# Start-up of the layer-0 phase: merged weight loads, reordered constant fills and square roots, early table load and PE warm-up

A Trainium2 kernel in raw Bass, reviewed for correctness before it was run.

## The reference

~~~python
import numpy as np
import jax
import jax.numpy as jnp
def _softmax(x, axis=-1):
    return jax.nn.softmax(x, axis=axis)
def _gelu(x):
    return jax.nn.gelu(x, approximate=True)
def _silu(x):
    return jax.nn.silu(x)
def _sigmoid(x):
    return jax.nn.sigmoid(x)
def _layernorm(x, axis=-1, eps=1e-5):
    m = jnp.mean(x, axis=axis, keepdims=True)
    v = jnp.var(x, axis=axis, keepdims=True)
    return (x - m) / jnp.sqrt(v + eps)
def _scatter_add(tgt, idx, src, axis=0):
    return tgt.at[idx].add(src)
def _segment_sum(src, seg, n):
    return jax.ops.segment_sum(src, seg, n)
kernel_name = 'mk_conv_seq_d2_conv_nchw64_685f7f'
def setup_inputs(seed: int = 0):
    np.random.seed(seed)
    _w = jnp.asarray
    def _rec_inputs():
        import jax
        import jax.numpy as jnp
        _gk = jax.random.key(seed)
        x = -0.0002023 + 1 * jax.random.normal(jax.random.fold_in(_gk, 1), (32, 64, 56, 56), jnp.float32)
        return x
    x = _rec_inputs()
    def _L0_conv_setup():
        import jax, jax.numpy as jnp
        import numpy as np
        G = 8
        CPG = 8
        C = G * CPG
        OC2 = CPG * (CPG + 1) // 2
        OC3 = CPG * (CPG + 1) * (CPG + 2) // 6
        CONV3_SCALE = 0.1
        _I2, _J2 = np.triu_indices(CPG)
        _T3 = np.array([(i, j, k) for i in range(CPG) for j in range(i, CPG) for k in range(j, CPG)], dtype=np.int32)
        _I3, _J3, _K3 = (_T3[:, 0], _T3[:, 1], _T3[:, 2])
        key = jax.random.key(seed)
        ks = jax.random.split(key, 5)
        B, H, W = (32, 56, 56)
        inp = jax.random.normal(ks[0], (B, C, H, W), dtype=jnp.float32)
        W2 = jax.random.normal(ks[1], (G, CPG, OC2), dtype=jnp.float32) * (1.0 / np.sqrt(OC2))
        b2 = jax.random.normal(ks[2], (C,), dtype=jnp.float32) * 0.01
        W3 = jax.random.normal(ks[3], (G, CPG, OC3), dtype=jnp.float32) * (1.0 / np.sqrt(OC3))
        b3 = jax.random.normal(ks[4], (C,), dtype=jnp.float32) * 0.01
        beta2 = jnp.ones((1, C, 1, 1), dtype=jnp.float32)
        beta3 = jnp.ones((1, C, 1, 1), dtype=jnp.float32)
        return {'inp': inp, 'W2': W2, 'b2': b2, 'W3': W3, 'b3': b3, 'beta2': beta2, 'beta3': beta3}
    _L0_conv_all = _L0_conv_setup()
    _L0_conv_in = {k: v for k, v in _L0_conv_all.items() if k in ('W2', 'b2', 'W3', 'b3', 'beta2', 'beta3', )}
    del _L0_conv_all
    def _L1_conv_setup():
        import jax, jax.numpy as jnp
        import numpy as np
        N, C, H, W = (8, 64, 56, 56)
        NL_C = 0.5
        EPS = 1e-05
        def _bn(x, gamma, beta, mean, var):
            inv = jax.lax.rsqrt(var + EPS)
            return (x - mean[:, None, None]) * (inv * gamma)[:, None, None] + beta[:, None, None]
        key = jax.random.key(seed)
        ks = jax.random.split(key, 11)
        l = jax.random.normal(ks[0], (N, C, H, W), jnp.float32)
        w_inside = jax.random.normal(ks[1], (C, C, 1, 1), jnp.float32) * 0.1
        gamma1 = jax.random.normal(ks[2], (C,), jnp.float32)
        beta1 = jax.random.normal(ks[3], (C,), jnp.float32)
        mean1 = jax.random.normal(ks[4], (C,), jnp.float32)
        var1 = jax.random.uniform(ks[5], (C,), jnp.float32, 0.5, 1.5)
        w_dw = jax.random.normal(ks[6], (C, 1, 3, 3), jnp.float32) * 0.1
        gamma2 = jax.random.normal(ks[7], (C,), jnp.float32)
        beta2 = jax.random.normal(ks[8], (C,), jnp.float32)
        mean2 = jax.random.normal(ks[9], (C,), jnp.float32)
        var2 = jax.random.uniform(ks[10], (C,), jnp.float32, 0.5, 1.5)
        return dict(l=l, w_inside=w_inside, gamma1=gamma1, beta1=beta1, mean1=mean1, var1=var1, w_dw=w_dw, gamma2=gamma2, beta2=beta2, mean2=mean2, var2=var2)
    _L1_conv_all = _L1_conv_setup()
    _L1_conv_in = {k: v for k, v in _L1_conv_all.items() if k in ('w_inside', 'gamma1', 'beta1', 'mean1', 'var1', 'w_dw', 'gamma2', 'beta2', 'mean2', 'var2', )}
    del _L1_conv_all
    return {
        "x": x,
        "L0_conv_W2": _L0_conv_in["W2"],
        "L0_conv_b2": _L0_conv_in["b2"],
        "L0_conv_W3": _L0_conv_in["W3"],
        "L0_conv_b3": _L0_conv_in["b3"],
        "L0_conv_beta2": _L0_conv_in["beta2"],
        "L0_conv_beta3": _L0_conv_in["beta3"],
        "L1_conv_w_inside": _L1_conv_in["w_inside"],
        "L1_conv_gamma1": _L1_conv_in["gamma1"],
        "L1_conv_beta1": _L1_conv_in["beta1"],
        "L1_conv_mean1": _L1_conv_in["mean1"],
        "L1_conv_var1": _L1_conv_in["var1"],
        "L1_conv_w_dw": _L1_conv_in["w_dw"],
        "L1_conv_gamma2": _L1_conv_in["gamma2"],
        "L1_conv_beta2": _L1_conv_in["beta2"],
        "L1_conv_mean2": _L1_conv_in["mean2"],
        "L1_conv_var2": _L1_conv_in["var2"],
    }
def reference(x, L0_conv_W2, L0_conv_b2, L0_conv_W3, L0_conv_b3, L0_conv_beta2, L0_conv_beta3, L1_conv_w_inside, L1_conv_gamma1, L1_conv_beta1, L1_conv_mean1, L1_conv_var1, L1_conv_w_dw, L1_conv_gamma2, L1_conv_beta2, L1_conv_mean2, L1_conv_var2):
    import jax
    import jax.numpy as jnp
    def _L0_conv_ref(inp, W2, b2, W3, b3, beta2, beta3):
        import jax, jax.numpy as jnp
        import numpy as np
        G = 8
        CPG = 8
        C = G * CPG
        OC2 = CPG * (CPG + 1) // 2
        OC3 = CPG * (CPG + 1) * (CPG + 2) // 6
        CONV3_SCALE = 0.1
        _I2, _J2 = np.triu_indices(CPG)
        _T3 = np.array([(i, j, k) for i in range(CPG) for j in range(i, CPG) for k in range(j, CPG)], dtype=np.int32)
        _I3, _J3, _K3 = (_T3[:, 0], _T3[:, 1], _T3[:, 2])
        B, Ch, H, Wd = inp.shape
        x = inp.reshape(B, G, CPG, H, Wd)
        p2 = x[:, :, _I2] * x[:, :, _J2]
        y2 = jnp.einsum('bgihw,goi->bgohw', p2, W2).reshape(B, Ch, H, Wd) + b2[None, :, None, None]
        p3 = x[:, :, _I3] * x[:, :, _J3] * x[:, :, _K3]
        y3 = jnp.einsum('bgihw,goi->bgohw', p3, W3).reshape(B, Ch, H, Wd) + b3[None, :, None, None]
        return inp + y2 * beta2 + y3 * beta3 * CONV3_SCALE
    def _L1_conv_ref(l, w_inside, gamma1, beta1, mean1, var1, w_dw, gamma2, beta2, mean2, var2):
        import jax, jax.numpy as jnp
        import numpy as np
        N, C, H, W = (8, 64, 56, 56)
        NL_C = 0.5
        EPS = 1e-05
        def _bn(x, gamma, beta, mean, var):
            inv = jax.lax.rsqrt(var + EPS)
            return (x - mean[:, None, None]) * (inv * gamma)[:, None, None] + beta[:, None, None]
        n, n_in, h, w = l.shape
        c_red = int(NL_C * n_in)
        g = jax.lax.conv_general_dilated(l, w_inside, (1, 1), 'VALID', dimension_numbers=('NCHW', 'OIHW', 'NCHW'))
        g = jnp.clip(_bn(g, gamma1, beta1, mean1, var1), 0.0, 6.0)
        theta = l[:, :c_red]
        f = jnp.einsum('niab,nicd->nabcd', theta, theta)
        f = jax.nn.softmax(f.reshape(n, h * w, h, w), axis=1)
        f = jax.nn.softmax(f.reshape(n, h * w, h * w), axis=2)
        f = f.reshape(n, h, w, h, w)
        out = jnp.einsum('nabcd,nicd->niab', f, g)
        out = out / h * w
        out = jax.lax.conv_general_dilated(out, w_dw, (1, 1), ((1, 1), (1, 1)), dimension_numbers=('NCHW', 'OIHW', 'NCHW'), feature_group_count=n_in)
        out = _bn(out, gamma2, beta2, mean2, var2)
        return out + l
    def _gn(v, G=32, eps=1e-5):
        B_, C_, H_, W_ = v.shape
        g = v.reshape(B_, G, C_ // G, H_, W_)
        m = jnp.mean(g, axis=(2, 3, 4), keepdims=True)
        s = jnp.var(g, axis=(2, 3, 4), keepdims=True)
        return ((g - m) / jnp.sqrt(s + eps)).reshape(v.shape)
    def _ln_c(v, eps=1e-6):
        m = jnp.mean(v, axis=1, keepdims=True)
        s = jnp.var(v, axis=1, keepdims=True)
        return (v - m) / jnp.sqrt(s + eps)
    def _ln_t(v, eps=1e-5):
        m = jnp.mean(v, axis=-1, keepdims=True)
        s = jnp.var(v, axis=-1, keepdims=True)
        return (v - m) / jnp.sqrt(s + eps)
    def _to_tokens(v):
        B_, C_, H_, W_ = v.shape
        return v.reshape(B_, C_, H_ * W_).transpose(0, 2, 1)
    def _from_tokens(t, like):
        B_, C_, H_, W_ = like.shape
        return t.transpose(0, 2, 1).reshape(B_, C_, H_, W_)
    x = _L0_conv_ref(x, L0_conv_W2, L0_conv_b2, L0_conv_W3, L0_conv_b3, L0_conv_beta2, L0_conv_beta3)
    x = _L1_conv_ref(x, L1_conv_w_inside, L1_conv_gamma1, L1_conv_beta1, L1_conv_mean1, L1_conv_var1, L1_conv_w_dw, L1_conv_gamma2, L1_conv_beta2, L1_conv_mean2, L1_conv_var2)
    return x
_drawn_inputs = setup_inputs
def setup_inputs(seed=0):
    import zlib
    import numpy as np
    out = dict(_drawn_inputs(seed))
    spreads = {'L0_conv_beta2': (1.0, 0.2), 'L0_conv_beta3': (1.0, 0.6)}
    factors = {'L0_conv_b2': 8.0,
     'L0_conv_b3': 54.061,
     'L1_conv_var1': 184.369,
     'L1_conv_w_inside': 13.028,
     'L1_conv_mean1': 8.694}
    for name, (base, spread) in spreads.items():
        noise = np.random.default_rng([zlib.crc32(name.encode()), seed]).standard_normal(out[name].shape)
        drawn = base * np.exp(spread * noise) if base else spread * noise
        out[name] = jnp.asarray(drawn.astype(out[name].dtype))
    for name, factor in factors.items():
        out[name] = (out[name] * factor).astype(out[name].dtype)
    return out
~~~

## The kernel before

This version passed the check below.

Parts that the change does not touch are left out, as marked.

~~~python
from contextlib import ExitStack
import numpy as np
import concourse.bass as bass
import concourse.mybir as mybir
F32 = mybir.dt.float32
F32R = mybir.dt.float32r
ALU = mybir.AluOpType
ACT = mybir.ActivationFunctionType
AX = mybir.AxisListType
C, H, W = 64, 56, 56
HW = H * W
G, CPG = 8, 8
EPS = 1e-5
CH = 512
NX = 3
EARLY = 8
SPLIT_LATE = 9
FOLD_AT = 24
FIRST = (slice(0, CH), slice(CH, 3 * CH), slice(3 * CH, HW))
def pieces(u):
    c = CH * u
    n, lo = divmod(c, HW)
    hi = min(lo + CH, HW)
    first = [(n, lo, hi, 0)]
    return first if hi - lo == CH else first + [(n + 1, 0, CH - hi + lo, hi - lo)]
def pieces_to(u):
# ... lines 27 to 31 left out
NT = 25
HALF_KEYS = 24
PAIR = 2 * NT - 1
QC = 392
SC = 448
CT = HW // SC
NP = 3
SPARE = 1.6
WARM_FROM, WARM_SHARE, WARM_EACH = 400, 0.85, 175
GROUPS = [range(a, b) for a, b in ((0, 4), (4, 8), (8, 12), (12, 16), (16, 19), (19, 22), (22, 25))]
LAST_GROUPS = GROUPS[:-1] + [range(22, 24), range(24, 25)]
BATCHES = [range(0, 7), range(7, 13), range(13, 19), range(19, 25)]
RING = 10
HALF = 1536
POOL_OF = (2, 2, 2, 2, 2, 1, 0)
POOLED = [t for g, (r, m) in enumerate(zip(GROUPS, POOL_OF)) for t in (r[:m] if g else r[1:1 + m])]
POOLED_IN = 5
LAT = 60
HALO_LAST = (3, 4, 5, 6, 7, 8, 0, 1, 2)
LAST_ORDER = (3, 0, 2, 1)
TOP = 16
BELOW = ((16, 22), (22, 28))
HELPED = (6, 7, 8)
ZW = 400
SUM = -1
# ... lines 57 to 67 left out
def piece(m):
    s, c = divmod(m, NP)
    cuts = ((0, 3, 6, 7), (0, 2, 5, 7), (0, 1, 4, 7))[s % 3]
    k, bank = divmod(CT * s + cuts[c], 3)
    return s, cuts[c], cuts[c + 1], k, bank
def chunks(k, total):
    return [divmod(i, CT) for i in range(3 * k, min(3 * k + 3, CT * total))]
# ... lines 75 to 92 left out
def plan(n_img):
# ... lines 94 to 118 left out
    while n_a < 2 * total or main or cur is not None or n_ev < len(fills) or adds or conv:
# ... lines 120 to 194 left out
        elif best_p == now:
# ... lines 196 to 205 left out
            else:
# ... lines 207 to 213 left out
                at += 1
                if at == len(f.units):
                    ended[cur] = (3 * n_s - 1) // CT
                    if f.kind == "z" and f.j == 1:
# ... lines 218 to 254 left out
def layer0(nc, ctx, memory, a, x, yd, hld, n_img):
    def sb(name, shape, dt=F32):
        return memory.enter_context(nc.sbuf_tensor("l0_" + name, shape, dt))
    def sem(name):
        return ctx.enter_context(nc.semaphore("l0_" + name))
    X2 = [sb(f"X2{i}", [128, HW]) for i in range(NX)]
    XH = [sb(f"XH{i}", [128, CH], F32R) for i in range(2)]
    XX = [sb(f"XX{i}", [128, CH], F32R) for i in range(4)]
    P2 = [sb(f"P2{i}", [128, 2, CH]) for i in range(3)]
    XB = [sb(f"XB{i}", [128, 4, CH]) for i in range(3)]
    U = [sb(f"U{i}", [128, 4, CH]) for i in range(3)]
    self_ = sb("self", [128, 3, 128])
    sel = sb("sel", [128, 3, 128], F32R)
    R = sb("R", [128, 32])
    vec = sb("vec", [128, 3])
    Mm = sb("Mm", [128, 128])
    W3 = sb("W3", [128, 2, 128])
    W2 = sb("W2", [128, 2, 128])
    W1 = sb("W1", [128, 2, 128])
    WT = sb("WT", [128, 2, 128])
    be3 = sb("be3", [128, 2, 128])
    be2 = sb("be2", [128, 2, 128])
    bias = sb("bias", [128, 4])
    bt = sb("bt", [128, 2])
    YO = [sb(f"YO{i}", [128, HW]) for i in range(2)]
    TH = sb("TH", [128, HW // 4])
    HO = [sb(f"HO{i}", [128, HW // 4], F32R) for i in range(2)]
    LO = [sb(f"LO{i}", [128, HW // 4], F32R) for i in range(2)]
    SEL = memory.enter_context(nc.psum_tensor("l0_SEL", [128, 2, 2, 512], F32))
    TY = [memory.enter_context(nc.psum_tensor(f"l0_TY{i}", [128, 512], F32)) for i in range(4)]
    s_vec = sem("vec")
    s_sel = sem("sel")
    s_w3 = sem("w3")
    s_w2 = sem("w2")
    s_mm = sem("mm")
    s_b = sem("b")
    s_l0 = [sem(f"lfirst{i}") for i in range(2)]
# ... lines 292 to 295 left out
    v_sel = sem("vsel")
    v_w = sem("vw")
    v_b = sem("vb")
    v_wt = sem("vwt")
    p_w = sem("pw")
    p_sel = sem("psel")
    p_t = sem("pt")
    p_y = sem("py")
    a_s = sem("as")
    g_m = sem("gm")
    g_x = sem("gx")
    g_h = sem("gh")
    v_t = sem("vt")
    NU = HW * n_img // CH
    def t_use(u, j):
        return 4 * u + j + max(0, u - 1)
    def y_use(u):
        return 4 * min(u + 2, NU) + u
    def stored(e):
# ... lines 315 to 323 left out
    def sync(e, early, small):
# ... lines 325 to 333 left out
                c = 32 * (b // 2)
                e.dma_start(X2[0][32 * b:32 * b + 32, w], x[0, c:c + 32, w]).then_inc(s_l0[part] if part < 2 else s_ld[0], 16)
        def split_out(n):
            e.wait_ge(g_h, 2 * n + 2)
            for part, t in enumerate((HO[n % 2], LO[n % 2])):
                for j in range(4):
                    w = slice(HW // 4 * j, HW // 4 * (j + 1))
                    e.dma_start(hld[n, part, :, w], t[32 * j:32 * j + 32, :].bitcast(F32)).then_inc(s_hl[n % 2], 16)
        load_first(0)
        for k in range(2):
            e.dma_start(be3[64 * k:64 * k + 64, :, :].rearrange("p m c -> p (m c)"),
                        a["be3"][k].partition_broadcast(64)).then_inc(s_w3, 16)
        e.dma_start(W3[:, :, :], a["W3"]).then_inc(s_w3, 16)
        e.dma_start(W2[:, :, :], a["W2"]).then_inc(s_w2, 16)
        load_first(1)
        for dst, src in ((bias[:, :], a["bias"]), (R[:, :], a["R"])):
            e.dma_start(dst, src).then_inc(s_b, 16)
        load_first(2)
        small()
        for n in range(1, min(NX, n_img)):
            load(n)
        for n in range(n_img):
            if n + NX < n_img:
# ... lines 357 to 367 left out
            if n >= 1:
                split_out(n - 1)
            if EARLY <= n < EARLY + 2 * len(early) and (n - EARLY) % 2 == 0:
                for i in range(2):
                    e.wait_ge(s_st[i], 64)
                    e.wait_ge(s_hl[i], 128)
                early[(n - EARLY) // 2]()
        split_out(n_img - 1)
        stored(e)
    def gpsimd(e):
        def masked(u):
            if u >= 2:
                e.wait_ge(g_x, pieces_to(u - 2))
            for n, lo, hi, at in pieces(u):
                if u in (0, 1):
                    e.wait_ge(s_l0[u], 64)
                elif lo == 0 or u == 3:
                    e.wait_ge(s_ld[n % NX], 64 * (n // NX + 1))
                e.tensor_scalar(XH[u % 2][:, at:at + hi - lo], X2[n % NX][:, lo:hi], vec[:, 1:2], 0.0, ALU.mult, ALU.add)\
                 .then_inc(g_m, 1)
        def parts(u):
            e.wait_ge(g_m, pieces_to(u))
            if u >= 4:
                e.wait_ge(p_sel, 3 * (u - 3))
            for n, lo, hi, at in pieces(u):
                w = slice(at, at + hi - lo)
                e.tensor_tensor(XX[u % 4][:, w], X2[n % NX][:, lo:hi], XH[u % 2][:, w].bitcast(F32),
                                ALU.subtract).then_inc(g_x, 1)
# ... lines 396 to 398 left out
                e.wait_ge(s_hl[n % 2], 128 * (n // 2))
            e.tensor_copy(HO[n % 2][:, :], TH[:, :]).then_inc(g_h, 1)
            e.wait_ge(g_h, 2 * n + 1)
            e.tensor_tensor(LO[n % 2][:, :], TH[:, :], HO[n % 2][:, :].bitcast(F32), ALU.subtract).then_inc(g_h, 1)
        e.wait_ge(s_vec, 16)
        masked(0)
        for u in range(NU):
            if u < 3:
                parts(u)
            if u + 1 < NU:
                masked(u + 1)
            if u >= 3:
                parts(u)
            for n in range(n_img):
                if u == last_step(n) + SPLIT_LATE:
                    split(n)
        for n in range(n_img):
            if NU <= last_step(n) + SPLIT_LATE:
                split(n)
    def scalar(e, roots):
        e.dma_start(vec[:, :], a["vec"]).then_inc(s_vec, 16)
        e.dma_start(self_[:, :, :], a["sel"]).then_inc(s_sel, 16)
        for k in range(2):
            e.dma_start(be2[64 * k:64 * k + 64, :, :].rearrange("p m c -> p (m c)"),
                        a["be2"][k].partition_broadcast(64)).then_inc(s_w2, 16)
        for dst, src in ((Mm[:, :], a["Mm"]), (W1[:, :, :], a["W1"])):
            e.dma_start(dst, src).then_inc(s_mm, 16)
        e.wait_ge(s_vec, 16)
        roots(vec[0:65, 2:3], vec[:, 2:3])
        for u in range(NU):
            e.wait_ge(p_sel, 3 * u + 1)
            if u >= 3:
                e.wait_ge(p_t, 2 * (u - 2))
            e.activation(P2[u % 3][:, :, :], SEL[:, (3 * u) % 2, :, 0:CH], ACT.Square, bias=vec[:, 0:1])\
             .then_inc(a_s, 1)
            for k in range(2):
                e.wait_ge(p_sel, 3 * u + 2 + k)
                if u >= 3 and k == 0:
                    e.wait_ge(v_t, t_use(u - 3, 3) + 1)
                e.activation(XB[u % 3][:, k::2, :], SEL[:, (3 * u + 1 + k) % 2, :, 0:CH], ACT.Copy).then_inc(a_s, 1)
    def vector(e, fold, ahead_of_last):
        e.wait_ge(s_sel, 16)
        e.tensor_copy(sel[:, :, :], self_[:, :, :]).then_inc(v_sel, 1)
        e.wait_ge(s_w3, 48)
        e.scalar_tensor_tensor(out=W3[:, :, :], in0=W3[:, :, :], scalar=0.1, in1=be3[:, :, :], op0=ALU.mult, op1=ALU.mult)\
         .then_inc(v_w, 1)
        e.wait_ge(s_w2, 48)
        e.tensor_tensor(W2[:, :, :], W2[:, :, :], be2[:, :, :], ALU.mult).then_inc(v_w, 1)
        e.wait_ge(p_w, 1)
        e.tensor_copy(WT[:, :, :].rearrange("p m c -> p (m c)"), TY[0][:, 0:256]).then_inc(v_wt, 1)
        e.wait_ge(s_b, 32)
        e.scalar_tensor_tensor(out=bt[:, 1:2], in0=bias[:, 2:3], scalar=0.1, in1=bias[:, 3:4], op0=ALU.mult, op1=ALU.mult)\
         .then_inc(v_b, 1)
        e.wait_ge(v_wt, 1)
        e.wait_ge(v_b, 1)
        e.scalar_tensor_tensor(out=bt[:, 0:1], in0=bias[:, 0:1], scalar=bias[:, 1:2], in1=bt[:, 1:2], op0=ALU.mult, op1=ALU.add)\
         .then_inc(v_b, 1)
        e.wait_ge(v_b, 2)
        def outer(u, j):
            e.wait_ge(p_t, 2 * u + j // 2 + 1)
            e.wait_ge(a_s, 3 * u + 2 + j % 2)
            if u >= 3:
                e.wait_ge(p_y, u - 2)
            e.tensor_tensor(U[u % 3][:, j, :], TY[t_use(u, j) % 4][:, 0:CH], XB[u % 3][:, j, :], ALU.mult)\
             .then_inc(v_t, 1)
        def close(u):
            e.wait_ge(p_y, u + 1)
            for n, lo, hi, at in pieces(u):
                if lo == 0 and n >= 2:
                    e.wait_ge(s_st[n % 2], 64 * (n // 2))
                    e.wait_ge(s_th, 128 * (n - 1))
                ins = e.tensor_scalar(YO[n % 2][:, lo:hi], TY[y_use(u) % 4][:, at:at + hi - lo], bt[:, 0:1], None, ALU.add)
            ins.then_inc(v_t, 1)
        for u in range(NU):
            for j in range(4):
                outer(u, j)
            if u >= 1:
                close(u - 1)
            if u >= FOLD_AT:
                fold(u - FOLD_AT)
        e.wait_ge(g_x, pieces_to(NU - 1))
        ahead_of_last()
        close(NU - 1)
    def tensor(e, ahead_of_last):
        def select(u, s):
            i = 3 * u + s
            if s == 0:
                e.wait_ge(g_x, pieces_to(u))
            if i >= 2:
                e.wait_ge(a_s, i - 1)
            for h in range(2):
                r = slice(64 * h, 64 * h + 64)
                ins = e.matmul(SEL[:, i % 2, h, 0:CH], sel[r, s, :], XX[u % 4][r, :], start=True, stop=True)
            ins.then_inc(p_sel, 1)
        def products(u, h):
# ... lines 494 to 498 left out
            for j in range(2):
                r = slice(64 * j, 64 * j + 64)
                ins = e.matmul(TY[t_use(u, 2 * h + j) % 4][:, 0:CH], WT[r, h, :], P2[u % 3][r, h, :],
                               start=True, stop=True)
            ins.then_inc(p_t, 1)
        def sums(u):
            e.wait_ge(v_t, max(t_use(u, 3) + 1, y_use(u) - 3))
            for m in range(4):
                ins = e.matmul(TY[y_use(u) % 4][32 * m:32 * m + 32, 0:CH], R[:, :], U[u % 3][:, m, :],
                               start=True, stop=True)
            ins.then_inc(p_y, 1)
        e.wait_ge(s_mm, 32)
        e.matmul(TY[0][:, 0:256], Mm[:, :], W1[:, :, :].rearrange("p m c -> p (m c)"), start=True, stop=False)
        e.wait_ge(v_sel, 1)
        select(0, 0)
        select(0, 1)
        e.wait_ge(v_w, 1)
        e.matmul(TY[0][:, 0:256], Mm[:, :], W3[:, :, :].rearrange("p m c -> p (m c)"), start=False, stop=False)
        e.wait_ge(v_w, 2)
        e.matmul(TY[0][:, 0:256], Mm[:, :], W2[:, :, :].rearrange("p m c -> p (m c)"), start=False, stop=True)\
         .then_inc(p_w, 1)
        select(0, 2)
        e.wait_ge(s_b, 32)
        e.wait_ge(v_wt, 1)
        for u in range(NU):
            ahead = u + 1 < NU
            if ahead and u:
                select(u + 1, 0)
            products(u, 0)
# ... lines 528 to 536 left out
        selected(e)
        ahead_of_last()
        sums(NU - 1)
    return sync, gpsimd, scalar, vector, tensor, stored, multiplied, closed
def build(nc, a, out, n_img):
    x = a["x"].rearrange("n c h w -> n c (h w)")
    out = out.rearrange("n c h w -> n c (h w)")
    yd = nc.dram_tensor("yd", (n_img, C, HW), F32, kind="Internal").ap()
    hld = nc.dram_tensor("hld", (n_img, 2, 32, HW), F32, kind="Internal").ap()
# ... lines 546 to 549 left out
    with ctx:
        def sb(name, shape, dt=F32):
            return ctx.enter_context(nc.sbuf_tensor("at_" + name, shape, dt))
        def sem(name):
            return ctx.enter_context(nc.semaphore("at_" + name))
        THM = [sb(f"THM{i}", [128, HW], F32R) for i in range(2)]
        THS = sb("THS", [128, 2 * HALF], F32R)
        THL = sb("THL", [128, 2, 128], F32R)
        YT = [sb(f"YT{i}", [65, 896]) for i in range(2)]
        GT = [sb(f"GT{i}", [128, NT, C]) for i in range(2)]
        ZC = sb("ZC", [98, 32])
        MX = sb("MX", [128, 4, NP])
        NM = sb("NM", [128, 4])
        ZS = sb("ZS", [128, 4])
        RZ = sb("RZ", [128, 4])
        ones = sb("ones", [128, 3, 32])
        WG = sb("WG", [65, C])
# ... lines 567 to 571 left out
        with memory:
            l0_sync, l0_gpsimd, l0_scalar, l0_vector, l0_tensor, l0_stored, l0_multiplied, l0_closed = layer0(
                nc, ctx, memory, a, x, yd, hld, n_img)
        ring = sb("ring", [128, RING, HW])
        ACC = sb("ACC", [128, 4, QC])
        ZACC = sb("ZACC", [128, 2, ZW])
        OUTB = sb("OUTB", [128, HW // 2])
        CIN = sb("CIN", [128, 30, 58])
        ZB = sb("ZB", [128, 30, 56])
        ZP = sb("ZP", [128, HW])
        last = n_img - 1
        OUTL = GT[1 - last % 2][:, :, :].rearrange("p t c -> p (t c)")[:, 0:HW // 2]
        CINL = ZP[:, 0:30 * 58].rearrange("p (r w) -> p r w", w=58)
        taps = ring[:, (total - RING) % RING, 0:9 * 128].rearrange("p (v c) -> p v c", c=128)
        ZT = ring[:, (total - RING) % RING, 9 * 128:9 * 128 + 2 * ZW]
# ... lines 587 to 589 left out
        PS = ctx.enter_context(nc.psum_tensor("at_S", [128, 2, 3, 512], F32))
        AV = [ctx.enter_context(nc.psum_tensor(f"at_AV{i}", [128, 512], F32)) for i in range(2)]
        att = nc.dram_tensor("att", (2, C, HW), F32, kind="Internal").ap()
        zd = nc.dram_tensor("zd", (2, HW), F32, kind="Internal").ap()
        rzd = nc.dram_tensor("rzd", (2, HW), F32, kind="Internal").ap()
# ... lines 595 to 651 left out
        def _(e):
            def thm(n):
# ... lines 654 to 657 left out
                for blk in range(4):
                    e.dma_start(THM[n % 2][32 * blk:32 * blk + 32, :].bitcast(F32), hld[n, blk % 2]).then_inc(s_thm[n % 2], 16)
            def ths(n, h):
                lo, hi = (0, HALF) if h == 0 else (HALF, 2 * HALF)
# ... lines 662 to 699 left out
            def conv_in(n):
                if n == 0:
                    e.wait_ge(g_ms, 9)
                else:
                    e.wait_ge(g_done, n)
# ... lines 705 to 709 left out
                for p, r0, r1, d0, h in halves:
                    e.dma_start(ZB[p, d0:d0 + 29, :].rearrange("p r w -> p (r w)"),
                                rzd[n % 2, W * r0:W * r1].partition_broadcast(64)).then_inc(s_ep, 16)
                if n >= 1:
                    e.wait_ge(s_out, 32 * n)
# ... lines 715 to 762 left out
            def first_keys(h):
                for blk in range(2 * h, 2 * h + 2):
                    e.dma_start(THM[0][32 * blk:32 * blk + 32, :].bitcast(F32), hld[0, blk % 2]).then_inc(s_thm[0], 16)
            def shared_keys():
                e.wait_ge(g_ms, 7)
                for n in range(2):
                    thl(n)
            def first_y(h):
                e.wait_ge(g_yt, 3)
                for b in range(2 * h, 2 * h + 2):
                    yt(0, b)
            early = [lambda: first_keys(0), lambda: first_keys(1), lambda: ths(0, 0), lambda: ths(0, 1),
                     shared_keys, lambda: first_y(0), lambda: first_y(1)]
            def small():
                for dst, src in ((bn1[0:64, 4, :], a["wg"]), (w9[:, :], a["w9"])):
                    e.dma_start(dst, src).then_inc(s_c, 16)
            l0_sync(e, early, small)
            for _, f, args in sorted(todo, key=lambda v: v[0]):
                f(*args)
            e.wait_ge(s_out, 32 * n_img + 32)
        @block.gpsimd
        def _(e):
            e.memset(ones[:, 0, :], 1.0).then_inc(g_ms, 1)
            e.memset(ones[:, 1:3, :], 0.0).then_inc(g_ms, 1)
            e.wait_ge(g_ms, 2)
            for i in range(2):
                used, rest = (slice(64 * i, 64 * i + 64), slice(64 - 64 * i, 128 - 64 * i))
                e.memset(ones[used, 1 + i, :], 1.0).then_inc(g_ms, 1)
                e.memset(GT[i][rest, HALF_KEYS, :], 0.0).then_inc(g_ms, 1)
                e.wait_ge(g_ms, 4 + 2 * i)
            e.memset(THL[:, :, :].bitcast(F32), 0.0).then_inc(g_ms, 1)
            e.wait_ge(g_ms, 7)
            for i in range(2):
                e.memset(YT[i][64:65, :], 1.0).then_inc(g_yt, 1)
                e.wait_ge(g_yt, i + 1)
            e.memset(THM[1][64:65, 0:2 * 896].bitcast(F32), 1.0).then_inc(g_yt, 1)
            e.wait_ge(g_yt, 3)
            l0_gpsimd(e)
            l0_stored(e)
            e.memset(CIN[:, :, :], 0.0).then_inc(g_ms, 1)
            e.memset(ZB[:, :, :], 0.0).then_inc(g_ms, 1)
            k = [0]
            def link(ins):
                ins.then_inc(g_w, 1)
                k[0] += 1
                e.wait_ge(g_w, k[0])
            O3 = OUTB[:, :].rearrange("p (r w) -> p r w", w=W)
# ... lines 810 to 830 left out
            def convolve(n, step):
                v, part = divmod(step - 2, 2)
                i, j = divmod(v, 3)
                if step == 0:
                    e.wait_ge(s_ep, 64 * (n + 1))
                    link(e.tensor_tensor(CIN[:, :, 1:57], CIN[:, :, 1:57], ZB[:, :, :], ALU.mult))
                elif step == 1:
                    e.wait_ge(s_ob, 32 * (n + 1))
                    link(e.tensor_scalar(OUTB[:, :], OUTB[:, :], 1.0, bq[:, 4:5], ALU.mult, ALU.add))
                elif part == 0:
                    if n == last - 1 and v in HELPED:
                        return
                    link(e.tensor_scalar(T3, CIN[:, i:i + 28, j:j + 56], w9[:, v:v + 1], 0.0, ALU.mult, ALU.add))
                else:
                    term = T3
# ... lines 846 to 851 left out
                        e.tensor_tensor(O3, O3, term, ALU.add).then_inc(g_done, 1)
            e.wait_ge(v_wt, 1)
            for what, n, i in pool_order:
                if what == "add":
                    add(*n, i)
                else:
                    convolve(n, i)
        @block.scalar
        def _(e):
            def roots(eps1, eps2):
                for dst, src in ((bn1[:, 0:4, :].rearrange("p a c -> p (a c)"), a["bn1"].partition_broadcast(65)),
                                 (bn2[:, 0:4], a["bn2"])):
                    e.dma_start(dst, src).then_inc(s_bn, 16)
                e.wait_ge(s_bn, 32)
                e.activation(bn1[:, 3, :], bn1[:, 3, :], ACT.Sqrt, bias=eps1).then_inc(a_sq, 1)
                e.activation(bn2[:, 3:4], bn2[:, 3:4], ACT.Sqrt, bias=eps2).then_inc(a_sq, 1)
            l0_scalar(e, roots)
            def first(s):
                i = s % 4
                e.wait_ge(v_nm, s + 1)
                if s >= 4:
                    e.wait_ge(v_r, s - 3)
                v = ring[:, s % RING, :]
                e.activation(v, v, ACT.Exp, bias=NM[:, i:i + 1], accum_out=ZS[:, i:i + 1]).then_inc(a_p1, 1)
            def second(s):
                i = s % 4
# ... lines 878 to 894 left out
            e.wait_ge(s_ol, 32)
            e.activation(OUTL, OUTL, ACT.Identity, bias=bq[:, 4:5]).then_inc(a_ol, 1)
            last_store(e, 1)
        @block.vector
        def _(e):
            def fold(i):
                if i == 0:
                    e.wait_ge(a_sq, 2)
                    e.wait_ge(s_bn, 32)
                    e.wait_ge(s_c, 32)
                    e.reciprocal(bn1[:, 3, :], bn1[:, 3, :]).then_inc(v_w, 1)
                elif i == 4:
                    e.wait_ge(v_w, 1)
                    e.tensor_tensor(bn1[:, 0, :], bn1[:, 0, :], bn1[:, 3, :], ALU.mult).then_inc(v_w, 1)
                elif i == 8:
                    e.wait_ge(v_w, 2)
                    e.tensor_tensor(bn1[:, 2, :], bn1[:, 2, :], bn1[:, 0, :], ALU.mult).then_inc(v_w, 1)
                elif i == 12:
                    e.tensor_tensor(WG[0:64, :], bn1[0:64, 4, :], bn1[0:64, 0, :], ALU.mult).then_inc(v_w, 1)
                elif i == 16:
                    e.wait_ge(v_w, 3)
                    e.tensor_tensor(WG[64:65, :], bn1[64:65, 1, :], bn1[64:65, 2, :], ALU.subtract).then_inc(v_w, 1)
                elif i == 20:
                    e.reciprocal(bq[:, 0:1], bn2[:, 3:4]).then_inc(v_w, 1)
                elif i == 24:
                    e.wait_ge(v_w, 6)
                    e.tensor_tensor(bq[:, 1:2], bn2[:, 0:1], bq[:, 0:1], ALU.mult).then_inc(v_w, 1)
                elif i == 28:
                    e.wait_ge(v_w, 7)
                    e.tensor_tensor(bq[:, 2:3], bn2[:, 2:3], bq[:, 1:2], ALU.mult).then_inc(v_w, 1)
                elif i == 32:
                    e.wait_ge(v_w, 8)
                    e.tensor_tensor(bq[:, 4:5], bn2[:, 1:2], bq[:, 2:3], ALU.subtract).then_inc(v_w, 1)
                elif i == 36:
                    e.tensor_scalar(bq[:, 3:4], bq[:, 1:2], float(W) / float(H), None, ALU.mult).then_inc(v_w, 1)
                elif i == 40:
                    e.wait_ge(v_w, 10)
                    e.tensor_scalar(w9[:, :], w9[:, :], bq[:, 3:4], None, ALU.mult).then_inc(v_wt, 1)
            def copy(m):
                s, a_, b, k, bank = piece(m)
# ... lines 935 to 962 left out
            def last_shares():
# ... lines 964 to 968 left out
                e.wait_ge(v_bd, 5)
                e.transpose(ZT, rows).then_inc(v_lz, 1)
                e.wait_ge(v_lz, 1)
                e.reciprocal(ZT[:, 0:2 * ZW:32], ZT[:, 0:2 * ZW:32]).then_inc(v_lz, 1)
                e.wait_ge(v_lz, 2)
                e.transpose(rows, ZT).then_inc(v_lz, 1)
            def last_prepare():
                for i in range(2):
# ... lines 977 to 980 left out
            def last_rows():
                e.wait_ge(v_ev, len(fills))
                for i, k_ in enumerate(LAST_ORDER):
                    e.wait_ge(pe_b, i + 1)
                    e.tensor_tensor(CINL[:, 1 + 7 * k_:8 + 7 * k_, 1:57],
                                    PS[:, i // 3, i % 3, 0:QC].rearrange("p (r w) -> p r w", w=W),
                                    ACC[:, k_, :].rearrange("p (r w) -> p r w", w=W), ALU.mult).then_inc(v_sc, 1)
                e.wait_ge(v_bd, 5)
                e.wait_ge(v_sc, 4)
# ... lines 990 to 1002 left out
                for c, (r0, r1) in enumerate(BELOW):
                    e.wait_ge(pe_c, c + 1)
                    e.scalar_tensor_tensor(out=O3[:, r0:r1, :], in0=AV[c][:, 0:W * (r1 - r0)].rearrange("p (r w) -> p r w", w=W),
                                           scalar=bq[:, 3:4], in1=O3[:, r0:r1, :], op0=ALU.mult, op1=ALU.add).then_inc(v_fin, 1)
            def evacuate(f):
                fl, src = fills[f], AV[f % 2]
# ... lines 1009 to 1057 left out
        def _(e):
            def scores(k):
                if k >= 2:
                    e.wait_ge(v_m, copies(k - 2, total))
                for bank, (s, j) in enumerate(chunks(k, total)):
# ... lines 1063 to 1071 left out
                    for i, (n, t) in enumerate(of):
                        q = 128 * keys_of(n, t)
                        own = THS[:, q:q + 128] if len(of) == 1 else THL[:, i, :]
                        ins = e.matmul(PS[:, k % 2, bank, 0:SC], own, THM[n % 2][:, SC * j:SC * j + SC],
                                       start=(i == 0), stop=(i == len(of) - 1))
                ins.then_inc(pe_s, 1)
            def warm(k, f):
# ... lines 1079 to 1083 left out
                for _ in range(k):
                    e.matmul(AV[f % 2][0:96, 0:96], o, o, start=True, stop=True)
            def unit(f, i):
                fl = fills[f]
                dst = AV[f % 2]
                t = fl.units[i][0][0]
                if t == SUM:
# ... lines 1091 to 1104 left out
                for _, j in fl.units[i]:
                    if fl.kind == "g":
                        o = t - BATCHES[fl.i][0]
                        a_, b = (128 * o, 128 * o + 128) if t != HALF_KEYS else (128 * o - 64 * (fl.n % 2), 128 * o + 64)
                        ins = e.matmul(dst[0:b - a_, 64 * o:64 * o + 64], yt_of(4 * fl.n + fl.i)[:, a_:b],
                                       WG[:, :], start=True, stop=True)
                    elif fl.kind == "o":
                        q = QC * (4 * j + fl.j)
                        ins = e.matmul(dst[64 * j:64 * j + 64, 0:QC], GT[fl.n % 2][:, keys_of(fl.n, t), :],
                                       ring[:, slot, q:q + QC],
                                       start=(i == 0), stop=(i == len(fl.units) - 1))
                    else:
                        q = QC * (4 * fl.j + j)
                        v = ZP[:, q:q + QC] if t == SUM else ring[:, slot, q:q + QC]
                        ins = e.matmul(dst[32 * j:32 * j + 32, 0:QC], ones[:, part, :], v,
                                       start=(i == 0), stop=(i == len(fl.units) - 1))
                if i == len(fl.units) - 1:
                    ins.then_inc(pe_f, 1)
            l0_tensor(e, lambda: scores(0))
            l0_multiplied(e)
            e.wait_ge(g_ms, 7)
            for what, f, i in pe_order[1:]:
                if what == "S":
                    scores(f)
                elif what == "warm":
                    warm(f, i)
                else:
                    if i == 0 and f < 2:
                        l0_closed(e, f == 1)
                        e.wait_ge(g_yt, 3)
                    unit(f, i)
            e.wait_ge(g_cl, 5)
            e.wait_ge(v_m, NP * total)
            e.wait_ge(v_lz, 3)
            for i, k in enumerate(LAST_ORDER):
                for h in range(2):
                    ins = e.matmul(PS[64 * h:64 * h + 64, i // 3, i % 3, 0:QC], spread[:, k, :], ZACC[:, h, 0:QC],
                                   start=True, stop=True)
                ins.then_inc(pe_b, 1)
            e.wait_ge(s_tap, 16)
# ... lines 1145 to 1155 left out
def tables():
    pairs = [(i, j) for i in range(8) for j in range(i, 8) if i // 4 == j // 4]
    one = len(pairs) + 8
    sel = np.zeros((128, 3, 128), np.float32)
    vec = np.zeros((128, 3), np.float32)
    vec[:, 2] = EPS
    red = np.zeros((128, 32), np.float32)
    mm = np.zeros((128, 128), np.float32)
    for gl in range(4):
        b = 32 * gl
        for r, (i, j) in enumerate(pairs):
            mm[b + r, b + r] = 1.0 if i == j else 0.5
            if i != j:
                for v in (i, j):
                    mm[b + r, b + pairs.index((v, v))] = -0.5
        for v in range(8):
            mm[b + len(pairs) + v, b + len(pairs) + v] = 0.5
            mm[b + len(pairs) + v, b + pairs.index((v, v))] = -0.5
            mm[b + len(pairs) + v, b + one] = -0.5
        mm[b + one, b + one] = 1.0
        vec[b + len(pairs):b + one + 1, 0] = 1.0
        for h in range(2):
            for part in range(2):
                c = 64 * h + 32 * part + 8 * gl
                for r, form in enumerate(pairs + [(v,) for v in range(8)]):
                    for v in form:
                        sel[c + v, 0, b + r] = 1.0
                for o in range(8):
                    for i in range(8):
                        sel[c + i, 1 + gl // 2, 64 * (gl % 2) + 8 * o + i] = 1.0
    for h in range(2):
        vec[64 * h + 32:64 * h + 64, 1] = 1.0
    for gg in range(2):
        for o in range(8):
            red[64 * gg + 8 * o:64 * gg + 8 * o + 8, 8 * gg + o] = 1.0
    return sel, vec, red, mm, pairs
def lay_out(inputs):
    f = np.float32
    sel, rowc, red, mm, pairs = tables()
    W2, W3 = np.asarray(inputs["L0_conv_W2"]), np.asarray(inputs["L0_conv_W3"])
    t3 = [(i, j, k) for i in range(8) for j in range(i, 8) for k in range(j, 8)]
    t2 = [(i, j) for i in range(8) for j in range(i, 8)]
    w3, w2, w1 = (np.zeros((128, 2, 128), f) for _ in range(3))
    for g in range(8):
        h, gl = divmod(g, 4)
        for o in range(8):
            col = 64 * (gl % 2) + 8 * o
            for c, (i, j, k) in enumerate(t3):
                out_, pair = (i, (j, k)) if (j, k) in pairs else (k, (i, j))
                w3[32 * gl + pairs.index(pair), h, col + out_] = W3[g, o, c]
            for c, (i, j) in enumerate(t2):
                w2[32 * gl + len(pairs) + j, h, col + i] = W2[g, o, c]
            w1[32 * gl + len(pairs) + 8, h, col + o] = 1.0
    def rows(v):
        return np.repeat(v, 8).reshape(2, 2, 128).transpose(1, 0, 2).reshape(2, 256)
    def gapped(v):
        return np.concatenate([np.asarray(v).reshape(4, 16), np.zeros((4, 16), f)], 1).reshape(128)
    beta2, beta3 = (np.asarray(inputs[k]).reshape(C) for k in ("L0_conv_beta2", "L0_conv_beta3"))
    bias = np.stack([gapped(inputs["L0_conv_b2"]), gapped(beta2), gapped(inputs["L0_conv_b3"]), gapped(beta3)], 1)
    vec = {k: np.asarray(inputs["L1_conv_" + k]) for k in
           ("gamma1", "beta1", "mean1", "var1", "gamma2", "beta2", "mean2", "var2")}
    bn2 = np.stack([np.tile(vec[k], 2) for k in ("gamma2", "beta2", "mean2", "var2")], 1)
    w9 = np.asarray(inputs["L1_conv_w_dw"]).reshape(C, 9)
    return {
        "x": np.asarray(inputs["x"]),
        "sel": sel, "vec": rowc, "R": red, "Mm": mm, "W3": w3, "W2": w2, "W1": w1,
        "be3": rows(beta3), "be2": rows(beta2), "bias": bias,
        "bn1": np.concatenate([vec[k] for k in ("gamma1", "beta1", "mean1", "var1")]),
        "wg": np.asarray(inputs["L1_conv_w_inside"]).reshape(C, C).T,
        "bn2": bn2, "w9": np.concatenate([w9, w9], 0),
        "taps": np.stack([np.diag(np.concatenate([w9[:, v], w9[:, v]])) for v in range(9)], 1),
    }
def program(nc, arrays):
    a = {}
    for name, v in arrays.items():
        a[name] = nc.dram_tensor(f"in_{name}", v.shape, mybir.dt.from_np(v.dtype), kind="ExternalInput").ap()
    n_img = arrays["x"].shape[0]
    out = nc.dram_tensor("out_0", (n_img, C, H, W), F32, kind="ExternalOutput").ap()
    build(nc, a, out, n_img)
def kernel(**inputs):
    import concourse.bacc as bacc
    from concourse.bass_utils import run_bass_kernel_spmd
    arrays = {k: np.ascontiguousarray(v) for k, v in lay_out(inputs).items()}
    nc = bacc.Bacc("TRN2", target_bir_lowering=False, num_devices=1, dynamic_dma_scratch_size=1024)
    program(nc, arrays)
    r = run_bass_kernel_spmd(nc, [{f"in_{k}": v for k, v in arrays.items()}], core_ids=[0])
    return r.results[0]["out_0"]
~~~

## The change

The change shortens the time before the first layer-0 step runs at full rate. The host expands the beta factors and packs them beside W3 and W2, and Mm beside W1, so three full-width DMAs replace eight. A throwaway `ACT.Sqrt` brings the activation table in while the inputs load, with the real roots moved to step `ROOTS_AT`. Pool fills the later constants after its first step, and five matmuls on zeros keep TensorE busy until the weights arrive.

~~~diff
--- before.py
+++ after.py
@@ -13,8 +13,10 @@
 EPS = 1e-5
 CH = 512
 NX = 3
 EARLY = 8
+ROOTS_AT = 4
+FIRST_WARM = 5
 SPLIT_LATE = 9
 FOLD_AT = 24
 FIRST = (slice(0, CH), slice(CH, 3 * CH), slice(3 * CH, HW))
 def pieces(u):
@@ -266,15 +268,14 @@
     self_ = sb("self", [128, 3, 128])
     sel = sb("sel", [128, 3, 128], F32R)
     R = sb("R", [128, 32])
     vec = sb("vec", [128, 3])
-    Mm = sb("Mm", [128, 128])
-    W3 = sb("W3", [128, 2, 128])
-    W2 = sb("W2", [128, 2, 128])
-    W1 = sb("W1", [128, 2, 128])
+    M1 = sb("M1", [128, 3 * 128])
+    Mm, W1 = M1[:, 0:128], M1[:, 128:384]
+    W3b = sb("W3b", [128, 2, 256])
+    W2b = sb("W2b", [128, 2, 256])
+    W3, W2 = W3b[:, 0, :], W2b[:, 0, :]
     WT = sb("WT", [128, 2, 128])
-    be3 = sb("be3", [128, 2, 128])
-    be2 = sb("be2", [128, 2, 128])
     bias = sb("bias", [128, 4])
     bt = sb("bt", [128, 2])
     YO = [sb(f"YO{i}", [128, HW]) for i in range(2)]
     TH = sb("TH", [128, HW // 4])
@@ -301,8 +302,9 @@
     p_sel = sem("psel")
     p_t = sem("pt")
     p_y = sem("py")
     a_s = sem("as")
+    a_t = sem("at")
     g_m = sem("gm")
     g_x = sem("gx")
     g_h = sem("gh")
     v_t = sem("vt")
@@ -339,13 +341,9 @@
                 for j in range(4):
                     w = slice(HW // 4 * j, HW // 4 * (j + 1))
                     e.dma_start(hld[n, part, :, w], t[32 * j:32 * j + 32, :].bitcast(F32)).then_inc(s_hl[n % 2], 16)
         load_first(0)
-        for k in range(2):
-            e.dma_start(be3[64 * k:64 * k + 64, :, :].rearrange("p m c -> p (m c)"),
-                        a["be3"][k].partition_broadcast(64)).then_inc(s_w3, 16)
-        e.dma_start(W3[:, :, :], a["W3"]).then_inc(s_w3, 16)
-        e.dma_start(W2[:, :, :], a["W2"]).then_inc(s_w2, 16)
+        e.dma_start(W2b[:, :, :], a["W2"]).then_inc(s_w2, 16)
         load_first(1)
         for dst, src in ((bias[:, :], a["bias"]), (R[:, :], a["R"])):
             e.dma_start(dst, src).then_inc(s_b, 16)
         load_first(2)
@@ -373,9 +371,9 @@
                     e.wait_ge(s_hl[i], 128)
                 early[(n - EARLY) // 2]()
         split_out(n_img - 1)
         stored(e)
-    def gpsimd(e):
+    def gpsimd(e, between):
         def masked(u):
             if u >= 2:
                 e.wait_ge(g_x, pieces_to(u - 2))
             for n, lo, hi, at in pieces(u):
@@ -404,8 +402,10 @@
         masked(0)
         for u in range(NU):
             if u < 3:
                 parts(u)
+            if u == 0:
+                between()
             if u + 1 < NU:
                 masked(u + 1)
             if u >= 3:
                 parts(u)
@@ -414,19 +414,19 @@
                     split(n)
         for n in range(n_img):
             if NU <= last_step(n) + SPLIT_LATE:
                 split(n)
-    def scalar(e, roots):
+    def scalar(e, root_inputs, roots):
         e.dma_start(vec[:, :], a["vec"]).then_inc(s_vec, 16)
         e.dma_start(self_[:, :, :], a["sel"]).then_inc(s_sel, 16)
-        for k in range(2):
-            e.dma_start(be2[64 * k:64 * k + 64, :, :].rearrange("p m c -> p (m c)"),
-                        a["be2"][k].partition_broadcast(64)).then_inc(s_w2, 16)
-        for dst, src in ((Mm[:, :], a["Mm"]), (W1[:, :, :], a["W1"])):
-            e.dma_start(dst, src).then_inc(s_mm, 16)
+        e.dma_start(W3b[:, :, :], a["W3"]).then_inc(s_w3, 16)
+        e.dma_start(M1[:, :], a["M1"]).then_inc(s_mm, 16)
+        root_inputs()
         e.wait_ge(s_vec, 16)
-        roots(vec[0:65, 2:3], vec[:, 2:3])
+        e.activation(bt[:, 1:2], vec[:, 2:3], ACT.Sqrt).then_inc(a_t, 1)
         for u in range(NU):
+            if u == ROOTS_AT:
+                roots(vec[0:65, 2:3], vec[:, 2:3])
             e.wait_ge(p_sel, 3 * u + 1)
             if u >= 3:
                 e.wait_ge(p_t, 2 * (u - 2))
             e.activation(P2[u % 3][:, :, :], SEL[:, (3 * u) % 2, :, 0:CH], ACT.Square, bias=vec[:, 0:1])\
@@ -438,16 +438,17 @@
                 e.activation(XB[u % 3][:, k::2, :], SEL[:, (3 * u + 1 + k) % 2, :, 0:CH], ACT.Copy).then_inc(a_s, 1)
     def vector(e, fold, ahead_of_last):
         e.wait_ge(s_sel, 16)
         e.tensor_copy(sel[:, :, :], self_[:, :, :]).then_inc(v_sel, 1)
-        e.wait_ge(s_w3, 48)
-        e.scalar_tensor_tensor(out=W3[:, :, :], in0=W3[:, :, :], scalar=0.1, in1=be3[:, :, :], op0=ALU.mult, op1=ALU.mult)\
+        e.wait_ge(s_w3, 16)
+        e.scalar_tensor_tensor(out=W3, in0=W3, scalar=0.1, in1=W3b[:, 1, :], op0=ALU.mult, op1=ALU.mult)\
          .then_inc(v_w, 1)
-        e.wait_ge(s_w2, 48)
-        e.tensor_tensor(W2[:, :, :], W2[:, :, :], be2[:, :, :], ALU.mult).then_inc(v_w, 1)
+        e.wait_ge(s_w2, 16)
+        e.tensor_tensor(W2, W2, W2b[:, 1, :], ALU.mult).then_inc(v_w, 1)
         e.wait_ge(p_w, 1)
         e.tensor_copy(WT[:, :, :].rearrange("p m c -> p (m c)"), TY[0][:, 0:256]).then_inc(v_wt, 1)
         e.wait_ge(s_b, 32)
+        e.wait_ge(a_t, 1)
         e.scalar_tensor_tensor(out=bt[:, 1:2], in0=bias[:, 2:3], scalar=0.1, in1=bias[:, 3:4], op0=ALU.mult, op1=ALU.mult)\
          .then_inc(v_b, 1)
         e.wait_ge(v_wt, 1)
         e.wait_ge(v_b, 1)
@@ -478,9 +479,9 @@
                 fold(u - FOLD_AT)
         e.wait_ge(g_x, pieces_to(NU - 1))
         ahead_of_last()
         close(NU - 1)
-    def tensor(e, ahead_of_last):
+    def tensor(e, warm_up, ahead_of_last):
         def select(u, s):
             i = 3 * u + s
             if s == 0:
                 e.wait_ge(g_x, pieces_to(u))
@@ -506,17 +507,18 @@
             for m in range(4):
                 ins = e.matmul(TY[y_use(u) % 4][32 * m:32 * m + 32, 0:CH], R[:, :], U[u % 3][:, m, :],
                                start=True, stop=True)
             ins.then_inc(p_y, 1)
-        e.wait_ge(s_mm, 32)
-        e.matmul(TY[0][:, 0:256], Mm[:, :], W1[:, :, :].rearrange("p m c -> p (m c)"), start=True, stop=False)
+        warm_up(TY[1])
+        e.wait_ge(s_mm, 16)
+        e.matmul(TY[0][:, 0:256], Mm, W1, start=True, stop=False)
         e.wait_ge(v_sel, 1)
         select(0, 0)
         select(0, 1)
         e.wait_ge(v_w, 1)
-        e.matmul(TY[0][:, 0:256], Mm[:, :], W3[:, :, :].rearrange("p m c -> p (m c)"), start=False, stop=False)
+        e.matmul(TY[0][:, 0:256], Mm, W3, start=False, stop=False)
         e.wait_ge(v_w, 2)
-        e.matmul(TY[0][:, 0:256], Mm[:, :], W2[:, :, :].rearrange("p m c -> p (m c)"), start=False, stop=True)\
+        e.matmul(TY[0][:, 0:256], Mm, W2, start=False, stop=True)\
          .then_inc(p_w, 1)
         select(0, 2)
         e.wait_ge(s_b, 32)
         e.wait_ge(v_wt, 1)
@@ -791,14 +793,15 @@
                 e.memset(GT[i][rest, HALF_KEYS, :], 0.0).then_inc(g_ms, 1)
                 e.wait_ge(g_ms, 4 + 2 * i)
             e.memset(THL[:, :, :].bitcast(F32), 0.0).then_inc(g_ms, 1)
             e.wait_ge(g_ms, 7)
-            for i in range(2):
-                e.memset(YT[i][64:65, :], 1.0).then_inc(g_yt, 1)
-                e.wait_ge(g_yt, i + 1)
-            e.memset(THM[1][64:65, 0:2 * 896].bitcast(F32), 1.0).then_inc(g_yt, 1)
-            e.wait_ge(g_yt, 3)
-            l0_gpsimd(e)
+            def constants_for_g():
+                for i in range(2):
+                    e.memset(YT[i][64:65, :], 1.0).then_inc(g_yt, 1)
+                    e.wait_ge(g_yt, i + 1)
+                e.memset(THM[1][64:65, 0:2 * 896].bitcast(F32), 1.0).then_inc(g_yt, 1)
+                e.wait_ge(g_yt, 3)
+            l0_gpsimd(e, constants_for_g)
             l0_stored(e)
             e.memset(CIN[:, :, :], 0.0).then_inc(g_ms, 1)
             e.memset(ZB[:, :, :], 0.0).then_inc(g_ms, 1)
             k = [0]
@@ -857,16 +860,17 @@
                 else:
                     convolve(n, i)
         @block.scalar
         def _(e):
-            def roots(eps1, eps2):
+            def root_inputs():
                 for dst, src in ((bn1[:, 0:4, :].rearrange("p a c -> p (a c)"), a["bn1"].partition_broadcast(65)),
                                  (bn2[:, 0:4], a["bn2"])):
                     e.dma_start(dst, src).then_inc(s_bn, 16)
+            def roots(eps1, eps2):
                 e.wait_ge(s_bn, 32)
                 e.activation(bn1[:, 3, :], bn1[:, 3, :], ACT.Sqrt, bias=eps1).then_inc(a_sq, 1)
                 e.activation(bn2[:, 3:4], bn2[:, 3:4], ACT.Sqrt, bias=eps2).then_inc(a_sq, 1)
-            l0_scalar(e, roots)
+            l0_scalar(e, root_inputs, roots)
             def first(s):
                 i = s % 4
                 e.wait_ge(v_nm, s + 1)
                 if s >= 4:
@@ -1119,9 +1123,14 @@
                         ins = e.matmul(dst[32 * j:32 * j + 32, 0:QC], ones[:, part, :], v,
                                        start=(i == 0), stop=(i == len(fl.units) - 1))
                 if i == len(fl.units) - 1:
                     ins.then_inc(pe_f, 1)
-            l0_tensor(e, lambda: scores(0))
+            def warm_up(bank):
+                e.wait_ge(g_ms, 7)
+                for _ in range(FIRST_WARM):
+                    e.matmul(bank[:, 0:256], THL[:, 0, :].bitcast(F32), THL[:, :, :].bitcast(F32).rearrange("p i c -> p (i c)"),
+                             start=True, stop=True)
+            l0_tensor(e, warm_up, lambda: scores(0))
             l0_multiplied(e)
             e.wait_ge(g_ms, 7)
             for what, f, i in pe_order[1:]:
                 if what == "S":
@@ -1206,9 +1215,11 @@
             for c, (i, j) in enumerate(t2):
                 w2[32 * gl + len(pairs) + j, h, col + i] = W2[g, o, c]
             w1[32 * gl + len(pairs) + 8, h, col + o] = 1.0
     def rows(v):
-        return np.repeat(v, 8).reshape(2, 2, 128).transpose(1, 0, 2).reshape(2, 256)
+        return np.repeat(np.repeat(v, 8).reshape(2, 2, 128).transpose(1, 0, 2).reshape(2, 1, 256), 64, 1).reshape(128, 256)
+    def with_factors(w, v):
+        return np.stack([w.reshape(128, 256), rows(v)], 1)
     def gapped(v):
         return np.concatenate([np.asarray(v).reshape(4, 16), np.zeros((4, 16), f)], 1).reshape(128)
     beta2, beta3 = (np.asarray(inputs[k]).reshape(C) for k in ("L0_conv_beta2", "L0_conv_beta3"))
     bias = np.stack([gapped(inputs["L0_conv_b2"]), gapped(beta2), gapped(inputs["L0_conv_b3"]), gapped(beta3)], 1)
@@ -1217,10 +1228,10 @@
     bn2 = np.stack([np.tile(vec[k], 2) for k in ("gamma2", "beta2", "mean2", "var2")], 1)
     w9 = np.asarray(inputs["L1_conv_w_dw"]).reshape(C, 9)
     return {
         "x": np.asarray(inputs["x"]),
-        "sel": sel, "vec": rowc, "R": red, "Mm": mm, "W3": w3, "W2": w2, "W1": w1,
-        "be3": rows(beta3), "be2": rows(beta2), "bias": bias,
+        "sel": sel, "vec": rowc, "R": red, "M1": np.concatenate([mm, w1.reshape(128, 256)], 1),
+        "W3": with_factors(w3, beta3), "W2": with_factors(w2, beta2), "bias": bias,
         "bn1": np.concatenate([vec[k] for k in ("gamma1", "beta1", "mean1", "var1")]),
         "wg": np.asarray(inputs["L1_conv_w_inside"]).reshape(C, C).T,
         "bn2": bn2, "w9": np.concatenate([w9, w9], 0),
         "taps": np.stack([np.diag(np.concatenate([w9[:, v], w9[:, v]])) for v in range(9)], 1),
~~~

## The check

The check is the build for the chip, then a run in the instruction-level simulator with its race detector on. The run must end, and the outputs must be finite and agree with the reference within bounds. The ways it can end:

A. it passes
B. a data race: two accesses to the same memory (SBUF, PSUM or DRAM) that nothing orders, a PSUM bank conflict among them
C. a semaphore race: a wait that different increments can meet, or an increment or clear that is not ordered with a wait and can change what the wait sees
D. deadlock or hang: instructions wait on each other for ever, whether the build finds the cycle, the simulator stops, or the run times out
E. NaN or inf turns up in an output or on the way
F. wrong values: finite, but they differ from the reference by more than the check allows
G. a read of memory that was never written or still holds another tile's data, or an access out of bounds
H. the build refuses the kernel: no space, an operand or instruction that the hardware rules do not allow, or a check of the builder such as low-precision accumulation
I. the chip stops the program with an error

## The review, before the run

**Packed weights.** The old code broadcast row k of `be3` to partitions 64k to 64k+63. The new `rows` makes the same (2, 256) array, repeats each row 64 times on axis 1 and reshapes to (128, 256). `with_factors` stacks this behind `w.reshape(128, 256)`, giving (128, 2, 256), the shape of `W3b` and `W2b`. `W3 = W3b[:, 0, :]` and `W3b[:, 1, :]` are both [128, 256], so the in-place products compute what they did before. `M1` is 128 + 256 = 384 columns, and `Mm` and `W1` slice it at 0:128 and 128:384. All arrays are float32.

**DMA counts.** `s_w3`, `s_w2` and `s_mm` each get one DMA of 16, and the waits fell from 48, 48 and 32 to 16. `s_bn` still gets two DMAs against 32. `s_vec`, `s_sel`, `s_b` and `s_c` are unchanged.

**SBUF space.** Before: 128 + 5·256 = 1408 floats per partition without WT. After: 384 + 512 + 512 = 1408. WT moves inside the region that `ring` later reuses. Its last reader is a layer-0 matmul, which precedes on TensorE the score matmuls that feed the later ring slots.

**Throwaway root.** ScalarE writes `bt[:, 1:2]` after `e.wait_ge(s_vec, 16)`. VectorE overwrites that column only after `e.wait_ge(a_t, 1)`, and nothing reads it earlier. The input is EPS, so the root is finite. The call relies on the default bias, since `activation` takes bias as optional. ScalarE's path to `a_t` needs only the vec DMA, so there is no cycle.

**Moved roots.** `fold(0)` waits `a_sq` ≥ 2 at VectorE step 24, and ScalarE issues both roots before its step 4. Steps 0 to 3 do not depend on `fold`. `vec` is never rewritten in layer 0.

**Moved memsets.** `constants_for_g` runs once, at u == 0, between `parts(0)` and `masked(1)`. It touches row 64 of YT and of `THM[1]`, and no layer-0 buffer. The visible users take their own wait: `first_y` has `e.wait_ge(g_yt, 3)`, and TensorE repeats it before the first fills. `first_keys` writes only `THM[0]`. The total of `g_yt` remains 3.

**Warm-up, the place that deserves the least trust.** It reads THL and writes `TY[1]`.
- Initialisation: the Pool increments of `g_ms` are 1, 2, then 3–4 and 5–6 in the loop, then 7 for the whole of THL. `e.wait_ge(g_ms, 7)` therefore covers every byte read. These memsets come before `l0_gpsimd`, so no cycle arises.
- Later writer: `shared_keys` loads THL by DMA at image 8 + 2·4 = 16. By then sync has passed `split_out`, which waits `g_h`. Pool raises `g_h` in `split` after `parts(u)` has waited `p_sel`, and TensorE raises `p_sel` after the warm-up. The read is thus ordered before the write.
- PSUM: five start/stop matmuls write `TY[1][:, 0:256]`. The next writer is `products(0, 0)` with `t_use(0, 1)` = 1, also on TensorE and with `start=True`. The Trainium skill's TensorE page says matmuls start and complete in program order, and the existing `warm` repeats writes to one bank in the same way. VectorE first reads `TY[1]` after `p_t`. `TY[0]`, which holds the open WT accumulation, is a different bank.
- Operands: lhsT is [128, 128] and rhs [128, 256], both bitcast to float32. The output is 256 columns, within one bank.

**WT accumulation.** The three matmuls keep start, middle and stop. `v_w` 1 and 2 still precede the second and third, and `p_w` still precedes the copy.

**Semaphore races.** `a_t` has one producer and one wait. `g_ms` and `g_yt` have only Pool as producer. Nothing clears a semaphore.

**Numerics.** The operand values and the arithmetic on real data are unchanged. The zero matmul results are overwritten.

The remaining doubt lies in the builder's acceptance of the bias-less Sqrt and in the omitted lines that use THM and THL.

Chances: A 93%, B 2.5%, C 0.5%, D 1%, E 0.3%, F 0.7%, G 0.7%, H 1.2%, I 0.1%.

Forecast: A

## The result

The version failed with a data race.

~~~text
RaceCondition: Serialization hazard (Pool instruction with Q7 core 4 writing SBUF partitions 64-79 then Pool instruction with Q7 core 0 writing SBUF partitions 64-79): the earlier instruction is Pool instruction #14 and engine Pool is only synchronized with Pool instructions through #13 when the current instruction issues; two Q7 cores both reading, or both writing, the same 16 SBUF partitions at the same time can corrupt data and hang the Pool engine (seen on trn2 hardware). Make the Pool engine wait for the earlier instruction's completion before it issues the current one.
Earlier instruction:
I-3087 :  PL TensorTensor wait:S[l0_gm]>=1 out=[dt.float32r@l0_XX0_set:[[512, 128], [1, 512]]] in=[dt.float32@l0_X20_set:[[3136, 128], [1, 512]], dt.float32@l0_XH0_set:[[512, 128], [1, 512]]] op=AluOpType.subtract  update:S[l0_gx]++1
Current instruction:
I-3088 :  PL Memset out=[dt.float32@at_YT0_set+57344:[[896, 1], [1, 896]]] mode=Const constant=1065353216  update:S[at_gyt]++1
~~~

## The repair

A later version passed the same check. Against the failing version:

~~~diff
--- before.py
+++ after.py
@@ -398,18 +398,19 @@
             e.tensor_copy(HO[n % 2][:, :], TH[:, :]).then_inc(g_h, 1)
             e.wait_ge(g_h, 2 * n + 1)
             e.tensor_tensor(LO[n % 2][:, :], TH[:, :], HO[n % 2][:, :].bitcast(F32), ALU.subtract).then_inc(g_h, 1)
         e.wait_ge(s_vec, 16)
         masked(0)
         for u in range(NU):
             if u < 3:
                 parts(u)
             if u == 0:
+                e.wait_ge(g_x, 1)
                 between()
             if u + 1 < NU:
                 masked(u + 1)
             if u >= 3:
                 parts(u)
             for n in range(n_img):
                 if u == last_step(n) + SPLIT_LATE:
                     split(n)
         for n in range(n_img):
~~~

## Why

**The fault.** The change moved three Pool memsets from the front of the Pool program into the layer-0 loop. They now run right after `parts(0)`, through these lines:

- `if u == 0:`
- `between()`

The first memset is `e.memset(YT[i][64:65, :], 1.0).then_inc(g_yt, 1)`. It starts at partition 64 and covers one partition. No wait stands between it and the subtraction issued by `parts(0)`.

**Order of events.** At u = 0, `parts(0)` first waits on `g_m`, so `masked(0)` has completed. It then issues one `tensor_tensor` over all 128 partitions. `pieces(0)` gives c = 0, lo = 0 and hi = 512, hence a single piece and a single increment of `g_x`. The tool's earlier instruction matches this: it waits for `l0_gm` ≥ 1, writes `l0_XX0`, and increments `l0_gx`.

`between()` comes next and issues the memset of `at_YT0`, which is the tool's current instruction. That instruction carries no wait in the printed text.

The tool gives partitions 64–79 of the subtraction to Q7 core 4, and the memset at partition 64 to core 0. This fits a count of the memset's cores from the instruction's own start partition. Two cores may then write the same group of 16 partitions at once. The tool says Pool is synchronized only through #13, while the subtraction is #14.

No byte is shared: `XX[0]` and `YT[0]` are different tensors. The hazard concerns the group of partitions and the two cores that serve it.

**Why the old place was safe.** There the `YT[0]` memset followed `e.wait_ge(g_ms, 7)`. Each `YT` memset was followed by `e.wait_ge(g_yt, i + 1)`, and the `THM[1]` memset by `e.wait_ge(g_yt, 3)`. The waits inside and after the group moved with it. The wait in front did not: `e.wait_ge(g_ms, 7)` stayed at the old place and says nothing about the subtraction. By contrast, `masked(1)` after `parts(0)` needed no wait in the old code. Both begin at partition 0 and span all 128, so each core stays in its own group.

**The repair.** It adds one line before `between()`: `e.wait_ge(g_x, 1)`. In the lines shown, only `parts` increments `g_x`, and up to this point it has issued exactly one increment. The value 1 therefore means that the subtraction has completed. The Trainium skill's GPSIMD Engine Reference says that an instruction completes only when all eight cores have finished, so core 4 is done before core 0 starts on partition 64.

This is a cure and not a way of silencing the check, because it orders the two instructions that the message names. The existing `e.wait_ge(g_yt, 3)` orders the memsets before `masked(1)`. The wait adds no cycle, since the subtraction depends on nothing that comes after it.

**What is unrelated.** The printed repair is that single line, and the version with it passed. The packed weight loads, the early and moved square roots, `a_t`, the TensorE warm-up and the host layout all remain in it, so none of them caused the failure.

**Not settled.** The run stopped at the first memset. Whether the memsets of `YT[1]` and `THM[1]` would also have been refused behind the unfinished subtraction is not run.

## On a chip

Harm on a chip is possible: the tool message says that two Q7 cores both writing the same 16 partitions can corrupt data and hang the Pool engine, as seen on trn2 hardware. The skill's GPSIMD page supports part of this, saying that consecutive Pool instructions do not hold the eight cores back from each other, but it measures stale reads and not this pair of writes. No chip run of this kernel is shown, so how often it would strike here is open.

## The review in hindsight

The miss is in the paragraph on the moved memsets: "It touches row 64 of YT and of `THM[1]`, and no layer-0 buffer." From that the review took it that distinct buffers on one engine need no ordering. It traced the users of the constants and the total of `g_yt`. It named `parts(0)` as the step just before and row 64 as the place, but did not ask whether a wait stands between that subtraction and the memset.

The code gave a warning. The three memsets write three different tensors on one engine, yet the old code waits on Pool's own semaphores before, between and after them. No data dependency explains these waits. The one before the block and the one after it stand where the start partition changes between 0 and 64, which points to the cores. Checking which of them travelled with the block shows that `e.wait_ge(g_ms, 7)` stayed behind, and that the new predecessor is the unwaited `g_x` subtraction.

The core number itself was harder to foresee. A fixed map of core k to partitions 16k to 16k+15 puts partition 64 on core 4 in both instructions. The tool's message fits a count from the instruction's start instead. The review did not raise the question under either map, and left B at 2.5%.

## What to carry to other kernels

When a Pool instruction is moved, compare its partition range with those of the Pool instructions before and after it that no wait separates from it. Treat a same-engine wait with no data dependency behind it as protection, and check that the wait before a moved block has a counterpart at the new place.
